# A change to a kernel

A Trainium2 kernel in Tile. Each change is traced through the code before it is run; then its result is given, and at the end why.

## The inputs

The reference program's inputs, by name, type and shape:

~~~text
L0_attn_u: float32 [4, 1024, 256]
L0_attn_in_proj_w: float32 [1288, 256]
L0_attn_conv_w: float32 [768, 1, 4]
L0_attn_conv_b: float32 [768]
L0_attn_dt_bias: float32 [8]
L0_attn_A_log: float32 [3, 8]
L0_attn_D: float32 [8]
L0_attn_norm_w: float32 [512]
L0_attn_out_proj_w: float32 [256, 512]
L0_ffn_gate_w: float32 [8, 256]
L0_ffn_gate_b: float32 [8]
L0_ffn_w1: float32 [8, 256, 352]
L0_ffn_b1: float32 [8, 352]
L0_ffn_w3: float32 [8, 256, 352]
L0_ffn_b3: float32 [8, 352]
L0_ffn_w2: float32 [8, 352, 256]
L0_ffn_b2: float32 [8, 256]
L0_ffn_sw1: float32 [256, 352]
L0_ffn_sb1: float32 [352]
L0_ffn_sw3: float32 [256, 352]
L0_ffn_sb3: float32 [352]
L0_ffn_sw2: float32 [352, 256]
L0_ffn_sb2: float32 [256]
~~~

## The kernel

This version passes the check below. Parts that the changes do not touch are left out, as marked.

~~~python
from contextlib import ExitStack
import concourse.bass as bass
import concourse.tile as tile
from concourse import mybir
from concourse.masks import make_identity
from concourse._compat import with_exitstack
F32 = mybir.dt.float32
I32 = mybir.dt.int32
ENG = mybir.EngineType
AF = mybir.ActivationFunctionType
ALU = mybir.AluOpType
AX = mybir.AxisListType
PSUM = bass.MemoryType.PSUM
P = 128
D = 256
KD = D // P
D_INNER = 512
N_STATE = 128
N_HEADS = 8
# ... lines 20 to 22 left out
CONV_DIM = D_INNER + 2 * N_STATE
NCC = CONV_DIM // P
NYC = D_INNER // P
D_PROJ = D_INNER + CONV_DIM + N_HEADS
E = 8
H = 352
HCH = [(0, 128), (128, 128), (256, 96)]
T = 512
NSUB = T // P
EPS = 1e-5
HCK = 3
HX = HCK * P
CUTS = (5, 7)
DX = D + 4
# ... lines 37 to 39 left out
C_CB = C_CW + NCC * D_CONV
C_NW = C_CB + NCC
C_ALL = C_NW + NYC
# ... lines 43 to 48 left out
def kernel_body(
    ctx: ExitStack,
    tc: tile.TileContext,
    u: bass.AP,
    in_wT: bass.AP,
    out_wT: bass.AP,
    gate_wT: bass.AP,
    cols: bass.AP,
# ... lines 57 to 62 left out
    sw2: bass.AP,
    b2: bass.AP,
    out: bass.AP,
):
    nc = tc.nc
    B, L, _ = u.shape
# ... lines 69 to 76 left out
    def pool_in(stack, name, bufs, **kw):
        return stack.enter_context(tc.tile_pool(name=name, bufs=bufs, **kw))
    const = pool_in(ctx, "const", 1)
    k1 = pool_in(ctx, "k1", 1)
    k2 = pool_in(ctx, "k2", 2)
    k3 = pool_in(ctx, "k3", 3)
    k4 = pool_in(ctx, "k4", 4)
    k6 = pool_in(ctx, "k6", 6)
    k12 = pool_in(ctx, "k12", 12)
    ps_m = pool_in(ctx, "ps_m", 3, space=PSUM)
    ps_h = pool_in(ctx, "ps_h", 2, space=PSUM)
    ps_p = pool_in(ctx, "ps_p", 2, space=PSUM)
    ps_z = pool_in(ctx, "ps_z", 1, space=PSUM)
    front, rest = ctx.enter_context(ExitStack()), ctx.enter_context(ExitStack())
    fx = [
        pool_in(front, "fx0", 1),
        pool_in(rest, "fx1", 1, side="right"),
    ]
    f1 = pool_in(front, "f1", 1)
    f2 = pool_in(rest, "f2", 2, side="right")
# ... lines 97 to 102 stand in the diff
    def tokens(x, at):
        b, hf = divmod(at, NHALF)
        return x[b, hf * T : (hf + 1) * T].rearrange("(c p) d -> p c d", p=P)
    def chunk_of(x, k):
        b, c = divmod(k, NHALF * NSUB)
        return x[b, c * P : (c + 1) * P]
    u_tiles = {}
    def load_u(at):
# ... lines 111 to 126 stand in the diff
    nc.gpsimd.memset(ones, 1.0)
    def triangle(name, base, step, channel):
        t = const.tile([P, P], F32, name=name)
        nc.gpsimd.affine_select(
            out=t, in_=ones, compare_op=ALU.is_ge, fill=0.0, base=base,
            pattern=[[step, P]], channel_multiplier=channel,
        )
        return t
    le = triangle("le", 0, 1, -1)
    gt = triangle("gt", -1, -1, 1)
    HH = N_HEADS // 2
    SH = [P, HH, P]
    ident4 = const.tile(SH, F32, name="ident4")
    nc.gpsimd.tensor_copy(ident4, bc(ident.unsqueeze(1), SH))
    mhalf = const.tile([P, 1], F32, name="mhalf")
    nc.gpsimd.memset(mhalf, -0.5)
    ea = const.tile([P, N_SCALES, N_HEADS], F32, name="ea")
# ... lines 144 to 146 left out
    a_neg = const.tile([P, N_HEADS], F32, name="a_neg")
    nc.vector.tensor_add(a_neg, ea[:, 0], ea[:, 1])
    nc.vector.tensor_add(a_neg, a_neg, ea[:, 2])
    nc.vector.tensor_scalar_mul(a_neg, a_neg, -1.0 / N_SCALES)
    daT = []
    for i in range(2):
        t = const.tile([NS, P], F32, name=f"daT{i}")
        nc.gpsimd.memset(t[:, 0:1], 0.0)
        daT.append(t)
    lt = triangle("lt", -1, 1, -1)
    rank = const.tile([P, E], F32, name="rank")
    for e in range(E):
        nc.gpsimd.memset(rank[:, e : e + 1], float(E - e))
    def counting(name, n):
        i = const.tile([P, n], I32, name=name + "_i")
        nc.gpsimd.iota(i, pattern=[[1, n]], base=0, channel_multiplier=0)
        f = const.tile([P, n], F32, name=name)
        nc.gpsimd.tensor_copy(f, i)
        return f
# ... lines 166 to 184 stand in the diff
                for c, (h0, hn) in enumerate(HCH):
                    col = c0 + e * 3 + c
                    nc.sync.dma_start(
# ... lines 188 to 212 stand in the diff
            many = (w1, w3)[w]
            nc.sync.dma_start(
                out=w13[:, e, :, w], in_=many[e].rearrange("(k p) h -> p k h", p=P)
            )
            hold["base"] = k2.tile([P, H], F32, tag="base", name=f"base_{e}_{w}")
            nc.sync.dma_start(out=hold["base"], in_=many[e][0].partition_broadcast(P))
            if w == 1:
                nc.sync.dma_start(out=w2_sb[2][: H - 2 * P, e], in_=w2[e][2 * P : H])
        def less_row_0():
            nc.vector.tensor_tensor(
                w13[:, e, :, w], w13[:, e, :, w],
                bc(hold["base"].unsqueeze(1), [P, KD, H]), ALU.subtract,
            )
        put(place, load)
        put(place + 14.9, less_row_0)
        if w == 1:
            put(place + 17.0, first_biases, lambda w, h0, hn: w13[0:1, e, 0, w, h0 : h0 + hn], e)
    hid = []
    for i in range(3):
        t = const.tile([P, HX], F32, name=f"hid{i}")
        nc.gpsimd.memset(t[:, H:], 0.0)
        nc.gpsimd.memset(t[:, H : H + 1], 1.0)
        hid.append(t)
    pad = const.tile([P, DX], F32, name="pad")
    nc.gpsimd.memset(pad, 0.0)
    numbers = const.tile([P, NCHUNK + 1], I32, name="numbers")
    nc.gpsimd.iota(numbers, pattern=[[P, NCHUNK + 1]], base=0, channel_multiplier=1)
    token_no = const.tile([P, NCHUNK], F32, name="token_no")
# ... lines 241 to 243 left out
    accd = [tc.dram_tile((NTOK + P, D), F32, name=f"acc{j}") for j in range(2)]
    dad = [tc.dram_tile((NS, P), F32, name=f"dad{t}") for t in range(NTILE)]
    def clear_rest():
        nc.sync.dma_start(
            out=xs[E * ROWS :].rearrange("(j p) d -> p j d", p=P),
            in_=bc(pad.unsqueeze(1), [P, E - 1, DX]),
        )
        nc.sync.dma_start(out=accd[0][NTOK:], in_=pad[:, :D])
    def clear_sum(j):
        n = (NTOK // P + 1) // 3
        nc.sync.dma_start(
            out=accd[1][j * n * P : (j + 1) * n * P].rearrange("(j p) d -> p j d", p=P),
            in_=bc(pad[:, :D].unsqueeze(1), [P, n, D]),
        )
    def rsqrt(x):
        nc.gpsimd.tensor_scalar(x, x, EPS, None, ALU.add)
        nc.gpsimd.tensor_tensor(x, x, bc(mhalf, list(x.shape)), ALU.pow)
    SLOT = 16.4
    def ok(k):
        return 0 <= k < NCHUNK
    tile_state = [{} for _ in range(NTILE)]
    chunk_state = [{} for _ in range(NCHUNK)]
    def by_head(t):
        return t.rearrange("p (c h) -> p c h", h=N_HEADS)
    def head_row(ap):
# ... lines 269 to 275 stand in the diff
            st["uT"] = f2.tile([P, KD, T], F32, tag="uT", name=f"uT_{at}")
            u_sb = u_tiles.pop(at)
            for k in range(KD):
                pt = bank(ps_p, "pp", f"ptu_{at}_{k}")
                for i in range(NSUB):
                    nc.tensor.transpose(
                        pt[:, i * P : (i + 1) * P], u_sb[:, i, k * P : (k + 1) * P], ident
                    )
# ... lines 284 to 299 stand in the diff
                        pd[:, c * N_HEADS : (c + 1) * N_HEADS],
                        uT[:, k, c * P : (c + 1) * P],
                        win[:, k, D_PROJ - N_HEADS :],
                        start=(k == 0),
                        stop=(k == KD - 1),
                    )
        def begin():
            x = st["dt_x"] = small("dt_x")
            nc.vector.tensor_tensor(
                by_head(x), by_head(st["pd"][:, :NS]), head_row(rows_sb[:, R_DTB:R_ALOG]),
                ALU.add,
            )
            w = st["dt_w"] = small("dt_w")
            nc.vector.scalar_tensor_tensor(w, x, -1.0, x, ALU.mult, ALU.min)
        def exponential():
            nc.scalar.activation(st["dt_w"], st["dt_w"], AF.Exp)
        def series():
            w, x = st["dt_w"], st["dt_x"]
            s = small("dt_s")
            nc.vector.tensor_scalar_add(s, w, 2.0)
            nc.vector.reciprocal(s, s)
            nc.vector.tensor_mul(s, s, w)
            q = small("dt_q")
            nc.vector.tensor_mul(q, s, s)
            acc = small("dt_acc")
            nc.vector.tensor_scalar_mul(acc, q, 1.0 / 17)
            for n in (15, 13, 11, 9, 7, 5, 3):
                nc.vector.scalar_tensor_tensor(acc, acc, 1.0 / n, q, ALU.add, ALU.mult)
            nc.vector.scalar_tensor_tensor(acc, acc, 1.0, s, ALU.add, ALU.mult)
            nc.vector.tensor_scalar_max(x, x, 0.0)
            dt = small("dt")
            nc.vector.scalar_tensor_tensor(dt, acc, 2.0, x, ALU.mult, ALU.add)
# ... lines 332 to 346 stand in the diff
        def exponentials():
            da, pc = daT[at % 2], st["pc"]
            nc.scalar.activation(da[:, 1:], pc[:NS, 3 * NS + 1 : 3 * NS + P], AF.Exp)
            nc.sync.dma_start(out=dad[at], in_=da)
            dec = st["dec"] = k2.tile([P, 3 * NS], F32, tag="dec", name=f"dec_{at}")
            nc.scalar.activation(dec, pc[:, : 3 * NS], AF.Exp)
# ... lines 353 to 361 stand in the diff
        w = cols_sb[:, C_CW:C_CB].rearrange("p (c j) -> p c j", j=D_CONV)
        corr = k1.tile([P, NCC, n], F32, tag="corr", name=f"corr_{at}")
        part = k1.tile([P, NCC, n], F32, tag="part", name=f"part_{at}")
        for j in range(n):
            dst = corr if j == 0 else part
            nc.gpsimd.tensor_tensor(
                dst[:, :, : n - j], tail[:, :, j:], bc(w[:, :, j : j + 1], [P, NCC, n - j]),
                ALU.mult,
            )
            if j > 0:
                nc.gpsimd.tensor_add(
# ... lines 373 to 379 stand in the diff
        hold = {}
# ... lines 381 to 387 stand in the diff
                    win[:, k, D_INNER + c * P : D_INNER + (c + 1) * P],
                    st["uT"][:, k],
                    start=(k == 0),
                    stop=(k == KD - 1),
                )
        def this():
            nc.scalar.activation(
                st["xbc"][:, c], hold["pp"], AF.Identity,
                bias=cols_sb[:, C_CB + c : C_CB + c + 1],
                scale=cols_sb[:, cw + D_CONV - 1 : cw + D_CONV],
            )
        def before(j):
            o = D_CONV - 1 - j
            cv = st["xbc"][:, c]
            nc.vector.scalar_tensor_tensor(
                cv[:, o:], hold["pp"][:, : T - o], cols_sb[:, cw + j : cw + j + 1], cv[:, o:],
                ALU.mult, ALU.add,
            )
        def ends():
            cv = st["xbc"][:, c]
            if hf == 0:
                nc.vector.tensor_copy(tail[:, c], hold["pp"][:, T - D_CONV + 1 :])
            else:
                nc.vector.tensor_add(
                    cv[:, : D_CONV - 1], cv[:, : D_CONV - 1], st["corr"][:, c]
                )
        def silu():
            nc.scalar.activation(st["xbc"][:, c], st["xbc"][:, c], AF.Silu)
        put(s, project)
        put(s + 1.75, this)
# ... lines 418 to 424 stand in the diff
    def at_of(k):
        at, i = divmod(k, NSUB)
        return tile_state[at], slice(i * P, (i + 1) * P), i * N_HEADS
    def per_head(t, h0):
        return bc(t[:, h0 : h0 + N_HEADS].unsqueeze(2), HP)
    stats = {}
    def stat_of(k):
        if k not in stats:
            stats[k] = k6.tile([P, 3], F32, tag="stat", name=f"stat_{k}")
        return stats[k]
    hstate = {}
    PER = NHALF * NSUB
    def moments(mv, x, n):
        st = k2.tile([P, 6], F32, tag="bn", name=f"bn_{n}")
        nc.vector.bn_stats(st, x)
        nc.vector.bn_aggr(mv, st)
    def gate(k):
        ch = chunk_state[k]
        def project():
            st, tok, _ = at_of(k)
            pz = ch["pz"] = bank(ps_z, "pz", f"pz_{k}")
            for j in range(KD):
                nc.tensor.matmul(
                    pz, st["uT"][:, j, tok], win[:, j, :D_INNER],
                    start=(j == 0), stop=(j == KD - 1),
                )
        def silu():
            nc.scalar.activation(ch["pz"], ch["pz"], AF.Silu)
        return {"pz": project, "sz": silu}
    def decays(k):
        ch = chunk_state[k]
        at, i = divmod(k, NSUB)
        def load(j):
            h0 = i * N_HEADS + j * HH
            da = ch[f"da{j}"] = f3.tile([P, HH * P], F32, tag="da", name=f"da_{k}_{j}")
            nc.sync.dma_start(
                out=da,
                in_=dad[at][h0 : h0 + HH].rearrange("h t -> (h t)").partition_broadcast(P),
            )
        def scan(j):
            el = ch[f"el{j}"] = k4.tile([P, HH * P], F32, tag="el", name=f"el_{k}_{j}")
# ... lines 466 to 468 left out
        return {
            "da0": lambda: load(0), "da1": lambda: load(1),
            "scan0": lambda: scan(0), "scan1": lambda: scan(1),
        }
    def turn_x(k):
        ch = chunk_state[k]
        st, tok, h0 = at_of(k)
        def new(tag, pool=k2):
            ch[tag] = pool.tile([P, D_INNER], F32, tag=tag, name=f"{tag}_{k}")
            return ch[tag]
        def turn():
            xbc = st["xbc"]
            bT = xbc[:, NYC, tok]
            ch["cT"] = xbc[:, NYC + 1, tok]
            pb = ch["pb"] = bank(ps_m, "ps", f"pb_{k}")
            nc.tensor.transpose(pb[:, :P], bT, ident)
            nc.tensor.matmul(pb[:, P : 2 * P], bT, ch["cT"], start=True, stop=True)
            px = ch["px"] = bank(ps_m, "ps", f"px_{k}")
            for c in range(NYC):
                nc.tensor.transpose(px[:, c * P : (c + 1) * P], xbc[:, c, tok], ident)
        def b():
            ch["b"] = k2.tile([P, P], F32, tag="b_sb", name=f"b_{k}")
            nc.scalar.copy(ch["b"], ch["pb"][:, :P])
        def x():
            nc.scalar.copy(new("x"), ch["px"])
        def xdt():
            nc.vector.tensor_tensor(
                heads(new("xdt")), heads(ch["px"]), per_head(st["dt"], h0), ALU.mult
            )
        def product(j):
            m = ch[f"el{j}"].rearrange("p (h t) -> p h t", h=HH)
            nc.vector.tensor_tensor(
                m, m, bc(ch["pb"][:, P : 2 * P].unsqueeze(1), SH), ALU.mult
            )
        def skip():
            nc.gpsimd.tensor_tensor(
                heads(new("y", k3)), heads(ch["x"]),
                bc(rows_sb[:, R_D:R_GB].unsqueeze(2), HP), ALU.mult,
            )
        def xw():
            nc.gpsimd.tensor_tensor(
                heads(new("xw")), heads(ch["x"]), per_head(st["dts"], h0), ALU.mult
            )
        return {
            "px": turn, "b": b, "x": x, "xdt": xdt, "skip": skip, "xw": xw,
            "el0": lambda: product(0), "el1": lambda: product(1),
        }
    def within(k):
        ch = chunk_state[k]
        def sums():
            py = ch["py"] = bank(ps_m, "ps", f"py_{k}")
            for h in range(N_HEADS):
                hd = slice(h * HEADDIM, (h + 1) * HEADDIM)
                m = ch[f"el{h // HH}"][:, h % HH * P : (h % HH + 1) * P]
                nc.tensor.matmul(py[:, hd], m, ch["xdt"][:, hd], start=True, stop=True)
        def add():
            nc.vector.tensor_add(ch["y"], ch["y"], ch["py"])
        return {"py": sums, "y_py": add}
    def across(k):
        ch = chunk_state[k]
        st, tok, h0 = at_of(k)
        first, last = k % PER == 0, k % PER == PER - 1
        def fade():
            h_new = ch["h"] = k2.tile([P, D_INNER], F32, tag="h", name=f"h_{k}")
            nc.gpsimd.tensor_tensor(
                heads(h_new), heads(hstate["h"]), per_head(st["dec"], 2 * NS + h0), ALU.mult
            )
        def before():
            pi = ch["pi"] = bank(ps_m, "ps", f"pi_{k}")
            nc.tensor.matmul(pi, ch["cT"], hstate["h"], start=True, stop=True)
        def scale():
            yi = ch["yi"] = k1.tile([P, D_INNER], F32, tag="yi", name=f"yi_{k}")
            for h in range(N_HEADS):
                hd = slice(h * HEADDIM, (h + 1) * HEADDIM)
                nc.scalar.activation(
                    yi[:, hd], ch["pi"][:, hd], AF.Copy,
                    scale=st["dec"][:, h0 + h : h0 + h + 1],
# ... lines 546 to 548 left out
        def state():
            pst = ch["pst"] = bank(ps_m, "ps", f"pst_{k}")
            nc.tensor.matmul(pst, ch["b"], ch["xw"], start=True, stop=True)
        def on():
            if not first:
                nc.vector.tensor_add(ch["h"], ch["h"], ch["pst"])
            else:
                ch["h"] = k2.tile([P, D_INNER], F32, tag="h", name=f"h_{k}")
                nc.vector.tensor_copy(ch["h"], ch["pst"])
            hstate["h"] = ch["h"]
        def square():
            nc.scalar.activation(
                ch["xdt"], ch["y"], AF.Square, scale=D_INNER**-0.5,
                accum_out=stat_of(k)[:, 0:1],
            )
        def gated():
            nc.vector.tensor_mul(ch["xw"], ch["y"], ch["pz"])
# ... lines 566 to 573 left out
    def mix_out(k):
        ch = chunk_state[k]
        def turn():
            pt = ch["pt"] = bank(ps_m, "ps", f"pt_{k}")
            for c in range(NYC):
                nc.tensor.transpose(
                    pt[:, c * P : (c + 1) * P], ch["xw"][:, c * P : (c + 1) * P], ident
                )
        def yT():
            ch["yT"] = k2.tile([P, D_INNER], F32, tag="yT", name=f"yT_{k}")
            nc.scalar.copy(ch["yT"], ch["pt"])
        def project():
            po = ch["pmo"] = bank(ps_m, "ps", f"pmo_{k}")
            for c in range(NYC):
                nc.tensor.matmul(
                    po[:, :D], ch["yT"][:, c * P : (c + 1) * P], wout[:, c],
                    start=(c == 0), stop=(c == NYC - 1),
                )
        def load():
            x1 = ch["x1"] = k12.tile([P, DX], F32, tag="x1", name=f"x1_{k}")
            nc.sync.dma_start(out=x1[:, :D], in_=chunk_of(u, k))
        def add():
            x1 = ch["x1"][:, :D]
            nc.vector.scalar_tensor_tensor(
                x1, ch["pmo"][:, :D], stat_of(k)[:, 0:1], x1, ALU.mult, ALU.add
            )
            moments(stat_of(k + 1)[:, 1:3], x1, f"a_{k}")
        return {"pt": turn, "yT": yT, "pmo": project, "load_x1": load, "x1": add}
    def deviations(k):
        def roots():
# ... lines 604 to 608 left out
            shift = stats[f"shift_{k}"] = k2.tile([P, 1], F32, tag="shift", name=f"shift_{k}")
            nc.gpsimd.tensor_scalar(shift, st[:, 1:2], st[:, 2:3], -1.0, ALU.mult, ALU.mult)
        def scale():
            x1 = chunk_state[k - 1]["x1"][:, :D]
# ... lines 613 to 616 left out
    def turn_x1(k):
        ch = chunk_state[k]
        def turn():
            pt = ch["ptx"] = bank(ps_m, "ps", f"ptx_{k}")
            for j in range(KD):
# ... lines 622 to 624 left out
        def copy():
            x1T = ch["x1T"] = k3.tile([P, KD, P], F32, tag="x1T", name=f"x1T_{k}")
            nc.scalar.copy(x1T.rearrange("p k t -> p (k t)"), ch["ptx"][:, :D])
# ... lines 628 to 631 left out
    def block(name, hold, weights, ps=(ps_m, "ps"), logits=None):
        def first(w):
            pw = hold[f"ph{w}"] = bank(ps_h, "ph", f"ph_{name}_{w}")
            for k in range(KD):
                rhs = weights(w, k)
                nc.tensor.matmul(
                    pw[:, : rhs.shape[-1]], hold["xT"][:, k], rhs,
                    start=(k == 0), stop=(k == KD - 1),
                )
        def h1():
            hold["h1"] = k2.tile([P, H], F32, tag="h1", name=f"h1_{name}")
            nc.scalar.copy(hold["h1"], hold["ph0"][:, :H])
        def product():
            hold["hid"] = hid[n_blocks[0] % len(hid)]
            n_blocks[0] += 1
            nc.vector.tensor_mul(hold["hid"][:, :H], hold["h1"], hold["ph1"][:, :H])
            if logits:
                logits(hold["ph1"])
        def silu():
            t = hold["hid"]
            nc.scalar.activation(t[:, :H], t[:, :H], AF.Silu)
        def turn():
            pt = hold["pt"] = bank(ps_m, "ps", f"pt_{name}")
            for c in range(HCK):
# ... lines 656 to 658 left out
        def hT():
            hold["hT"] = k2.tile([P, HX], F32, tag="hT", name=f"hT_{name}")
            nc.scalar.copy(hold["hT"], hold["pt"][:, :HX])
        def second():
            po = hold["po"] = bank(*ps, f"po_{name}")
            for c in range(HCK):
                nc.tensor.matmul(
                    po[:, :D], hold["hT"][:, c * P : (c + 1) * P], weights(None, c),
                    start=(c == 0), stop=(c == HCK - 1),
                )
        return {
            "ph0": lambda: first(0), "ph1": lambda: first(1), "h1": h1, "hid": product,
            "silu": silu, "pt_h": turn, "hT": hT, "po": second,
        }
    def shared(k):
        ch = chunk_state[k]
        at, i = divmod(k, NSUB)
        def weights(w, c):
            if w is None:
                return sw2_sb[:, c]
            return sw13[:, c, :H] if w == 0 else sw13[:, c, H:]
        def logits(ph):
            st = tile_state[at]
            if i == 0:
                st["logit"] = k2.tile([P, NSUB, E], F32, tag="logit", name=f"logit_{at}")
            nc.vector.tensor_copy(st["logit"][:, i], ph[:, H : H + E])
        hold = {}
        d = block(f"s_{k}", hold, weights, logits=logits)
# ... lines 687 to 690 left out
        def acc():
            t = k4.tile([P, D], F32, tag="yb", name=f"acc_{k}")
            nc.vector.tensor_add(t, ch["x1"][:, :D], hold["po"][:, :D])
            ins = nc.sync.dma_start(out=accd[0][k * P : (k + 1) * P], in_=t).ins
            if not early_tile(at):
                apart(ins, "late tokens", "early sums")
# ... lines 697 to 699 left out
    def route(at, s, gap=None):
# ... lines 701 to 703 left out
        def t(tag, shape=SE):
            r[tag] = k1.tile(shape, F32, tag=f"r_{tag}", name=f"r_{tag}_{at}")
            return r[tag]
        def greatest(x):
            m = t("m", [P, NSUB])
            nc.vector.tensor_reduce(m, x, AX.X, ALU.max)
            return bc(m.unsqueeze(2), SE)
        def begin():
            logit = tile_state[at]["logit"]
            nc.vector.tensor_tensor(t("score"), logit, greatest(logit), ALU.subtract)
        def exponential():
            nc.scalar.activation(r["score"], r["score"], AF.Exp)
        def first_of_greatest(x, only):
            sel = t("sel")
            nc.vector.tensor_tensor(sel, x, greatest(x), ALU.is_equal)
            nc.vector.tensor_tensor(sel, sel, bc(rank.unsqueeze(1), SE), ALU.mult)
            nc.vector.tensor_tensor(only, sel, greatest(sel), ALU.is_equal)
        def choose():
# ... lines 722 to 725 left out
            nc.vector.tensor_tensor(score, score, bc(sm.unsqueeze(2), SE), ALU.mult)
            left = t("left")
            nc.vector.tensor_tensor(
                left, score, bc(rows_sb[:, R_GB:R_ALL].unsqueeze(1), SE), ALU.add
# ... lines 730 to 738 left out
        def count():
# ... lines 740 to 742 left out
            run = r["run"] = k2.tile(
# ... lines 744 to 754 left out
        def rows():
            pr = r["pr"] = bank(ps_m, "ps", f"pr_{at}")
# ... lines 757 to 764 left out
        def pick():
            row = t("row")
            nc.vector.tensor_tensor(
                row, r["pr"][:, : NSUB * E].rearrange("p (i e) -> p i e", e=E),
                bc(eoff.unsqueeze(1), SE), ALU.add,
# ... lines 770 to 773 left out
            for n, of in enumerate(
                (row.unsqueeze(2), r["score"].unsqueeze(2), rank.unsqueeze(1).unsqueeze(1))
            ):
                nc.vector.tensor_tensor(pk, r["oh"], bc(of, S2E), ALU.mult)
                nc.vector.tensor_reduce(two[:, n], pk, AX.X, ALU.add)
            idx = k2.tile([P, NSUB * 2], I32, tag="r_idx", name=f"r_idx_{at}")
            nc.vector.tensor_copy(idx, two[:, 0].rearrange("p i j -> p (i j)"))
            tile_state[at]["idx"] = idx
        def information():
            two = r["two"]
            info = k2.tile([P, NSUB, DX - D], F32, tag="r_info", name=f"r_info_{at}")
# ... lines 785 to 789 left out
        if gap is None:
# ... lines 791 to 799 left out
        for place, f in zip(
            where,
            (begin, exponential, choose, choose_second, count, rows, pick, information),
        ):
            put(place, f)
# ... lines 805 to 810 left out
    def scatter(k):
        at, i = divmod(k, NSUB)
        idx, x1 = tile_state[at]["idx"], chunk_state[k]["x1"]
        nc.gpsimd.tensor_copy(x1[:, D:], tile_state[at]["info"][:, i])
# ... lines 815 to 826 left out
    def number(ap, engine, most):
        return nc.values_load(
            ap, engines=[engine], min_val=0, max_val=most,
# ... lines 830 to 833 left out
    def t_of(tag, shape, dtype=F32):
        tabs[tag] = k1.tile(shape, dtype, tag=f"t_{tag}", name=f"t_{tag}")
        return tabs[tag]
    def count_of(c):
        NJ = c * NSUB
        def rows():
            pn = bank(ps_m, "ps", f"pn_{c}")
            nc.tensor.matmul(pn[:, :E], ones, counts[c], start=True, stop=True)
            nc.vector.tensor_copy(t_of(f"n{c}", [P, E]), pn[:, :E])
        def blocks(which):
# ... lines 844 to 848 left out
            nc.vector.tensor_tensor(
                big, bc(n.unsqueeze(2), [P, E, NJ]), bc(no.unsqueeze(1), [P, E, NJ]), op
# ... lines 851 to 855 left out
    row_no = const.tile([P, NCHUNK + 1], F32, name="row_no")
    nc.gpsimd.tensor_scalar(row_no, block_no[:, : NCHUNK + 1], float(P), None, ALU.mult)
    def places(tag, b0, b1, end, step, ex_step, n):
        m = b1 - b0
        SM = [P, m, n]
        past, what = (
            k1.tile([P, 10 * 4 * E], F32, tag=f"t_{of}", name=f"t_{of}_{tag}")[:, : m * n]
# ... lines 863 to 866 left out
        def which():
            nc.vector.tensor_tensor(
                past, bc(block_no[:, b0:b1].unsqueeze(2), SM), bc(end.unsqueeze(1), SM),
                ALU.is_ge,
            )
            nc.vector.tensor_tensor(what, past, bc(step.unsqueeze(1), SM), ALU.mult)
        def rows():
# ... lines 874 to 877 left out
            if ex_step is not None:
                nc.vector.tensor_tensor(past, past, bc(ex_step.unsqueeze(1), SM), ALU.mult)
# ... lines 880 to 885 left out
    def first_table(s, gap):
# ... lines 887 to 899 left out
        for i, f in zip((2, 3, 3), places("1", 0, EARLY, end, step, None, E)):
            put(s + i * gap, f)
        put(s + 4 * gap, blocks, "need")
    def last_table(s, gap):
# ... lines 904 to 917 left out
        def ends():
            n = 4 * E
            running(end, length.rearrange("p a b -> p (a b)"), n)
            base = t_of("base", [P, n + 1])
            nc.vector.tensor_sub(
                base[:, :n], begun.rearrange("p a b -> p (a b)"), end
            )
            nc.vector.tensor_add(
                base[:, :n], base[:, :n], length.rearrange("p a b -> p (a b)")
            )
            nc.vector.scalar_tensor_tensor(
                base[:, :n].rearrange("p (a b) -> p a b", b=E),
                base[:, :n].rearrange("p (a b) -> p a b", b=E), float(P),
                bc(eoff.unsqueeze(1), [P, 4, E]), ALU.mult, ALU.add,
            )
            nc.vector.tensor_scalar(
                base[:, n:], end[:, n - 1 :], -float(P), float(E * ROWS), ALU.mult, ALU.add
            )
            nc.vector.tensor_sub(step, base[:, 1:], base[:, :n])
# ... lines 937 to 958 left out
        for i, b0 in enumerate(range(EARLY, NB, 10)):
            for f in places(
                f"2_{b0}", b0, min(b0 + 10, NB), end, step,
# ... lines 962 to 964 left out
    def open_experts():
        front.close()
        late["w2"] = pool_in(ctx, "bw", 1)
        for c in range(2):
            w2_sb[c] = late["w2"].tile([P, E, D], F32, name=f"w2_{c}")
            for e0 in range(0, E, 4):
                nc.scalar.dma_start(
                    out=w2_sb[c][:, e0 : e0 + 4],
                    in_=w2[e0 : e0 + 4, c * P : (c + 1) * P].rearrange("e p d -> p e d"),
                )
    def open_finish():
        rest.close()
        late["b"] = pool_in(ctx, "b6", 6, side="right")
    def chosen(b):
        n = f"c_{b}"
        hold = {}
        def load():
            xg = hold["xg"] = k12.tile([P, DX], F32, tag="x1", name=f"xg_{n}")
            at = number(tabs["row_i"][0:1, b : b + 1], ENG.SP, E * ROWS + (E - 2) * P)
            ins = nc.sync.dma_start(out=xg, in_=xs[bass.ds(at, P), :]).ins
            if b < EARLY:
                apart(ins, "early blocks", "late rows")
# ... lines 987 to 989 left out
        def turn():
            pt = hold["px"] = bank(ps_p, "pp", f"px_{n}")
            for k in range(KD):
# ... lines 993 to 995 left out
        def xT():
            xT = hold["xT"] = k3.tile([P, KD, P], F32, tag="x1T", name=f"xgT_{n}")
            nc.vector.tensor_copy(xT.rearrange("p k t -> p (k t)"), hold["px"][:, :D])
            nc.vector.memset(xT[0:1, 0], 1.0)
        def weight():
# ... lines 1001 to 1004 left out
            nc.vector.tensor_scalar(
                wt, xg[:, D + 2 : D + 3], tabs["ex"][:, b : b + 1], xg[:, D : D + 1],
                ALU.is_equal, ALU.mult,
            )
            nc.vector.tensor_add(wt, wt, xg[:, D + 1 : D + 2])
        def weights(w, k):
            one = hold["one"]
            ap = w2_sb[k][:, one] if w is None else w13[:, one, k, w]
            return ap.rearrange("p e h -> p (e h)")
        def yb():
            hold["yb"] = k4.tile([P, D], F32, tag="yb", name=f"yb_{n}")
            nc.scalar.activation(
                hold["yb"], hold["po"][:, :D], AF.Copy, scale=hold["wt"]
            )
        def add():
# ... lines 1020 to 1025 left out
            if b < EARLY:
                apart(s.ins, "early sums", "late tokens")
        return {
            **block(n, hold, weights, (ps_p, "pp")), "load": load, "which": which, "px": turn, "xT": xT,
            "weight": weight, "yb": yb, "add": add,
        }
    def finish(k):
        n = f"{k}"
        hold = {}
# ... lines 1035 to 1037 left out
        def load(j):
            x = hold[j] = late["b"].tile([P, 2, D], F32, tag=f"fin{j}", name=f"fin_{n}_{j}")
            nc.sync.dma_start(out=x, in_=of(accd[j]))
        def add():
            nc.vector.tensor_add(hold[0], hold[0], hold[1])
        def mean():
            mv = hold["mv"] = late["b"].tile([P, 2, 2], F32, tag="mv", name=f"mv_{n}")
            for c in range(2):
                moments(mv[:, c], hold[0][:, c], f"b_{n}_{c}")
# ... lines 1047 to 1054 left out
        def norm():
            x, mv = hold[0], hold["mv"]
            for c in range(2):
# ... lines 1058 to 1061 left out
                else:
                    nc.vector.tensor_scalar(
                        x[:, c], x[:, c], mv[:, c, 0:1], mv[:, c, 1:2], ALU.subtract, ALU.mult
# ... lines 1065 to 1069 left out
        return {"load": load, "add": add, "mean": mean, "root": root, "norm": norm}
    CHUNK = {
# ... lines 1072 to 1075 left out
        "da0": (-2, 9.0), "da1": (-2, 5.0), "scan0": (-1, 2.7), "scan1": (-2, 13.7),
        "px": (-1, 7.9), "b": (-1, 8.8), "x": (-1, 9.0), "el0": (-1, 8.8), "xdt": (-1, 9.4),
        "el1": (-1, 10.0), "skip": (-1, 10.2), "xw": (-1, 11.2),
        "ph0": (2, 5.5), "ph1": (2, 6.7), "h1": (2, 7.6), "hid": (2, 8.0), "silu": (2, 9.7),
        "pt": (0, 11.7), "yT": (0, 12.5), "pz": (-1, 12.1), "sz": (-1, 14.6),
        "pt_h": (2, 13.9), "hT": (2, 14.3), "pmo": (0, 14.2), "po": (2, 15.9),
        "roots": (0, 8.9), "norm": (0, 13.2),
    }
    BLOCK = {
        "load": -9.0, "which": -2.0, "px": -2.2, "xT": -1.1, "weight": -0.6, "ph0": 0.0,
        "h1": 1.3, "ph1": 1.5, "hid": 2.8, "silu": 3.4, "pt_h": 5.4, "hT": 5.8, "po": 7.1,
        "yb": 8.5, "add": 9.0,
    }
    FINISH = {"add": 4.4, "mean": 4.6, "root": 6.2, "norm": 8.8}
    GAP = 4.2
    END = NCHUNK * SLOT
    begins = [k * SLOT + 1.8 for k in range(NCHUNK - NSUB, NCHUNK)]
    line = [END + GAP * n for n in range(NB)]
    of_shared = {NCHUNK - 2: line.pop(2), NCHUNK - 1: line.pop(4)}
    begins += line
    SHARED = {
        "ptx": -1.5, "x1T": -1.2, "one": -0.9, "ph0": 0.0, "h1": 1.3, "ph1": 1.5, "hid": 2.8,
        "silu": 3.4, "pt_h": 5.4, "hT": 5.8, "po": 7.1, "acc": 8.5,
    }
    for k in range(NCHUNK + 1):
        ps = deviations(k)
        if ok(k):
            for f in (gate, decays, turn_x, within, across, mix_out, turn_x1, shared):
                ps.update(f(k))
        for name, f in ps.items():
            slot, place = CHUNK[name]
            place += (k + slot) * SLOT
            if k in of_shared and name in SHARED:
                place = of_shared[k] + SHARED[name]
# ... lines 1110 to 1125 stand in the diff
    n_first = 0
    for k in range(NCHUNK):
        at, i = divmod(k, NSUB)
        s = k * SLOT
        if i < 3:
            for j in range(2):
                if at + 1 < NTILE:
                    channels(at + 1, 2 * i + j, s + (2.0, 8.7)[j])
        elif at + 2 < NTILE:
            turn_u(at + 2, s + 2.0)
            steps(at + 2, s + 4.65)
        if i == 1 and at + 2 < NTILE:
            put(s, load_u, at + 2)
        if k % NSUB == 0 and at + 1 < NTILE:
            step_decays(at + 1, s + 10.35 + (SLOT if at == 0 else 0.0))
        if i < 3 and k >= 3 and n_first < 2 * E:
            load_first(n_first // 2, n_first % 2, s)
            n_first += 1
    for at in range(1, NTILE, NHALF):
        put((at - 1) * NSUB * SLOT - 0.5, carry, at)
    for at in range(NTILE):
# ... lines 1147 to 1156 left out
    after = of_shared[NCHUNK - 1] + GAP + 0.2
# ... lines 1158 to 1163 left out
    put(END, open_finish)
    for b in range(NB):
        for name, f in chosen(b).items():
            put(begins[b] + BLOCK[name], f)
    def finish_at(k, b, then=0.0):
        ps = finish(k)
        for n in (b, b + 1):
            put(begins[n] + 14.0, ps["load"], n % 2)
        for name, place in FINISH.items():
            put(begins[b + 1] + 14.0 + then + place, ps[name])
    begins.append(begins[-1] + GAP)
    ready = [2 * T * c // P + E - 2 for c in CUTS]
    for i in range(10):
        finish_at(2 * i, ready[0] + int(1.6 * i))
    for i in range(4):
        finish_at(NSUB * CUTS[0] + 2 * i, ready[1] + int(1.5 * i))
# ... lines 1180 to 1192 stand in the diff
    from concourse.bass_utils import run_bass_kernel_spmd as run
    a = {k: np.asarray(v) for k, v in inputs.items()}
    m = {k[len("L0_attn_"):]: v for k, v in a.items() if k.startswith("L0_attn_")}
    f = {k[len("L0_ffn_"):]: v for k, v in a.items() if k.startswith("L0_ffn_")}
    def hidden_cols(many, one):
        v = np.concatenate([many, one[None]], 0)
        v = np.pad(v, ((0, 0), (0, len(HCH) * P - H)))
        return v.reshape(E + 1, len(HCH), P).transpose(2, 0, 1).reshape(P, -1)
    def chunk_cols(v):
        return v.reshape(-1, P, v.shape[-1]).transpose(1, 0, 2).reshape(P, -1)
    cols = np.concatenate(
        [
            hidden_cols(f["b1"], f["sb1"]),
            hidden_cols(f["b3"], f["sb3"]),
            chunk_cols(m["conv_w"].reshape(CONV_DIM, D_CONV)),
# ... lines 1208 to 1212 left out
    rows = np.concatenate([m["dt_bias"], m["A_log"].reshape(-1), m["D"], f["gate_b"]])
    ins = {
        "u": m["u"],
        "in_wT": m["in_proj_w"].T,
        "out_wT": m["out_proj_w"].T,
        "gate_wT": f["gate_w"].T,
        "cols": cols,
# ... lines 1220 to 1225 left out
        "sw2": f["sw2"],
        "b2": np.concatenate([f["b2"], f["sb2"][None]], 0),
    }
    nc = bacc.Bacc("TRN2", target_bir_lowering=False, num_devices=1)
    arrays, args = {}, []
    for name, v in ins.items():
        v = np.ascontiguousarray(v)
        arrays[f"in_{name}_dram"] = v
        args.append(
            nc.dram_tensor(
                f"in_{name}_dram", v.shape, mybir.dt.from_np(v.dtype), kind="ExternalInput"
            ).ap()
        )
    args.append(nc.dram_tensor("out_dram", m["u"].shape, F32, kind="ExternalOutput").ap())
    with tile.TileContext(nc) as tc:
        kernel_body(tc, *args)
    r = run(nc, [arrays], core_ids=[0])
    return r.results[0]["out_dram"]
~~~

## The check

Each version is built for the chip and then run in the instruction-level simulator with its race detector on. The run must end, and the outputs must be finite and agree with the reference within bounds. A version can fail by a data race, a semaphore race, a deadlock, NaN or inf, wrong values, a read of memory that it has not written, or a refusal by the build. The simulator fills memory that was never written with NaN and refuses most reads of bytes that still belong to an earlier tile. Tile gives a tile its slot at its first write; tiles of one tag take their slots in the order in which the code first writes them, while other ready work may be reordered; a deadlock over slots is found when the kernel is built. The race detector takes semaphore waits and drains, with what follows from them, as order. Queue order serves between TensorE's matmuls and transposes, except in the row-tile case below; on another engine it does not order a compute instruction's write after an earlier compute instruction's read, whatever the distance. It also counts as data races, when nothing orders them, two engines on one PSUM bank and 32-partition quadrant, reads included; two matmuls from different row tiles of one tiling mode into one bank and quadrant; and two Pool instructions in which different Q7 cores both read or both write the same 16 partitions, the cores being counted from each operand's start partition. A wait on an engine's compute instruction covers its earlier compute instructions. Most reads of SBUF or PSUM bytes last written under another tensor's name are refused, padding included.

## Change 1, to the kernel above

~~~diff
--- before.py
+++ after.py
@@ -97,6 +97,7 @@
     f3 = pool_in(rest, "f3", 3, side="right")
     def bc(ap, shape):
         return ap.to_broadcast(shape)
+    ctx.enter_context(tc.manual_schedule())
     pieces = []
     def put(place, f, *args):
         pieces.append((place, len(pieces), f, args))
@@ -111,16 +112,30 @@
         u_sb = f1.tile([P, NSUB, D], F32, tag="u", name=f"u_{at}")
         nc.sync.dma_start(out=u_sb, in_=tokens(u, at))
         u_tiles[at] = u_sb
-    load_u(0)
+    u_tiles[0] = f1.tile([P, NSUB, D], F32, tag="u", name="u_0")
+    for i in range(NSUB):
+        (nc.sync, nc.scalar)[i // 2].dma_start(out=u_tiles[0][:, i], in_=chunk_of(u, i))
     win = const.tile([P, KD, D_PROJ], F32, name="win")
-    for k in range(KD):
-        nc.scalar.dma_start(out=win[:, k, :], in_=in_wT[k * P : (k + 1) * P, :])
     rows_sb = const.tile([P, R_ALL], F32, name="rows_sb")
+    cols_sb = const.tile([P, C_ALL], F32, name="cols_sb")
+    wout = const.tile([P, NYC, D], F32, name="wout")
+    in_w = in_wT.rearrange("(k p) d -> p k d", p=P)
+    def load_win(engine, c0, c1):
+        engine.dma_start(out=win[:, :, c0:c1], in_=in_w[:, :, c0:c1])
+    load_win(nc.scalar, D_INNER, D_INNER + 2 * P)
+    load_win(nc.sync, D_INNER + CONV_DIM, D_PROJ)
+    nc.scalar.dma_start(out=cols_sb, in_=cols)
     nc.sync.dma_start(out=rows_sb, in_=rows.partition_broadcast(P))
-    cols_sb = const.tile([P, C_ALL], F32, name="cols_sb")
-    nc.sync.dma_start(out=cols_sb, in_=cols)
-    wout = const.tile([P, NYC, D], F32, name="wout")
-    nc.scalar.dma_start(out=wout, in_=out_wT.rearrange("(c p) d -> p c d", p=P))
+    for c in (2, 4):
+        load_win(nc.sync, D_INNER + c * P, D_INNER + (c + 2) * P)
+    load_win(nc.sync, 0, D_INNER)
+    def load_wout():
+        nc.sync.dma_start(out=wout, in_=out_wT.rearrange("(c p) d -> p c d", p=P))
+    def scale_wout():
+        for c in range(NYC):
+            nc.vector.tensor_scalar_mul(
+                wout[:, c], wout[:, c], cols_sb[:, C_NW + c : C_NW + c + 1]
+            )
     ident = const.tile([P, P], F32, name="ident")
     make_identity(nc, ident)
     ones = const.tile([P, P], F32, name="ones")
@@ -166,19 +181,16 @@
     block_no = counting("block_no", NB)
     eoff = const.tile([P, E], F32, name="eoff")
     nc.gpsimd.tensor_scalar(eoff, block_no[:, :E], float(ROWS), None, ALU.mult)
-    for c in range(NYC):
-        nc.vector.tensor_scalar_mul(
-            wout[:, c], wout[:, c], cols_sb[:, C_NW + c : C_NW + c + 1]
-        )
     HG = 2 * H + E
     sw13 = const.tile([P, KD, HG], F32, name="sw13")
     sw2_sb = const.tile([P, HCK, D], F32, name="sw2_sb")
     w13 = const.tile([P, E, KD, 2, H], F32, name="w13")
     w2_sb = [None, None, const.tile([P, E, D], F32, name="w2_2")]
     nc.gpsimd.memset(w2_sb[2][H - 2 * P :], 0.0)
-    nc.sync.dma_start(
-        out=w2_sb[2][H - 2 * P : H - 2 * P + 1], in_=b2[:E].unsqueeze(0)
-    )
+    def load_b2():
+        nc.sync.dma_start(
+            out=w2_sb[2][H - 2 * P : H - 2 * P + 1], in_=b2[:E].unsqueeze(0)
+        )
     def first_biases(at, e):
         with nc.allow_non_contiguous_dma(reason="704 biases of an expert"):
             for w, c0 in enumerate((C_B1, C_B3)):
@@ -188,25 +200,37 @@
                         out=at(w, h0, hn),
                         in_=cols[:hn, col : col + 1].rearrange("p c -> c p"),
                     )
-    def load_shared():
+    def load_shared(place):
+        def part(w, src, base):
+            n = src.shape[-1]
+            x = sw13[:, :, w * H : w * H + n]
+            def load():
+                nc.sync.dma_start(out=x, in_=src.rearrange("(k p) h -> p k h", p=P))
+                base[w] = k2.tile([P, H], F32, tag="base", name=f"base_s_{w}")
+                nc.sync.dma_start(out=base[w][:, :n], in_=src[0].partition_broadcast(P))
+            def less_row_0():
+                nc.vector.tensor_tensor(
+                    x, x, bc(base[w][:, :n].unsqueeze(1), [P, KD, n]), ALU.subtract
+                )
+            put(place + 8.0 * w, load)
+            put(place + 8.0 * w + 11.0, less_row_0)
+        def second():
+            nc.gpsimd.memset(sw2_sb[H - 2 * P :, HCK - 1], 0.0)
+            nc.sync.dma_start(
+                out=sw2_sb[:, 0:2], in_=sw2[0 : 2 * P].rearrange("(c p) d -> p c d", p=P)
+            )
+            nc.sync.dma_start(out=sw2_sb[: H - 2 * P, 2], in_=sw2[2 * P : H])
+            nc.sync.dma_start(
+                out=sw2_sb[H - 2 * P : H - 2 * P + 1, HCK - 1], in_=b2[E : E + 1]
+            )
+        base = {}
         for w, src in enumerate((sw1, sw3, gate_wT)):
-            n = src.shape[-1]
-            part = sw13[:, :, w * H : w * H + n]
-            nc.sync.dma_start(out=part, in_=src.rearrange("(k p) h -> p k h", p=P))
-            base = k2.tile([P, H], F32, tag="base", name=f"base_s_{w}")
-            nc.sync.dma_start(out=base[:, :n], in_=src[0].partition_broadcast(P))
-            nc.vector.tensor_tensor(
-                part, part, bc(base[:, :n].unsqueeze(1), [P, KD, n]), ALU.subtract
-            )
-        nc.gpsimd.memset(sw2_sb[H - 2 * P :, HCK - 1], 0.0)
-        nc.sync.dma_start(
-            out=sw2_sb[:, 0:2], in_=sw2[0 : 2 * P].rearrange("(c p) d -> p c d", p=P)
+            part(w, src, base)
+        put(place + 20.0, second)
+        put(
+            place + 28.0, first_biases,
+            lambda w, h0, hn: sw13[0:1, 0, w * H + h0 : w * H + h0 + hn], E,
         )
-        nc.sync.dma_start(out=sw2_sb[: H - 2 * P, 2], in_=sw2[2 * P : H])
-        nc.sync.dma_start(
-            out=sw2_sb[H - 2 * P : H - 2 * P + 1, HCK - 1], in_=b2[E : E + 1]
-        )
-        first_biases(lambda w, h0, hn: sw13[0:1, 0, w * H + h0 : w * H + h0 + hn], E)
     def load_first(e, w, place):
         hold = {}
         def load():
@@ -269,7 +293,7 @@
         return bc(ap.unsqueeze(1), [P, NSUB, N_HEADS])
     def bank(pool, tag, name):
         return pool.tile([P, T], F32, tag=tag, name=name)
-    def turn_u(at, s):
+    def turn_u(at, s, places=(0.0, 1.0, 1.6)):
         st = tile_state[at]
         pts = []
         def begin():
@@ -284,16 +308,16 @@
                 pts.append(pt)
         def out_of(k):
             nc.scalar.copy(st["uT"][:, k], pts[k])
-        put(s, begin)
-        put(s + 1.0, out_of, 0)
-        put(s + 1.6, out_of, 1)
-    def steps(at, s):
+        put(s + places[0], begin)
+        put(s + places[1], out_of, 0)
+        put(s + places[2], out_of, 1)
+    def steps(at, s, places=(0.0, 1.9, 3.2, 6.8), ps=(ps_p, "pp")):
         st = tile_state[at]
         def small(tag, n=NS):
             return k2.tile([P, n], F32, tag=tag, name=f"{tag}_{at}")
         def project():
             uT = st["uT"]
-            pd = st["pd"] = bank(ps_p, "pp", f"pd_{at}")
+            pd = st["pd"] = bank(*ps, f"pd_{at}")
             for c in range(NSUB):
                 for k in range(KD):
                     nc.tensor.matmul(
@@ -332,15 +356,13 @@
             a = small("a")
             nc.vector.tensor_tensor(by_head(a), by_head(dt), head_row(a_neg), ALU.mult)
             st.update(dt=dt, a=a)
-        put(s, project)
-        put(s + 1.9, begin)
-        put(s + 3.2, exponential)
-        put(s + 6.8, series)
-    def step_decays(at, s):
+        for place, f in zip(places, (project, begin, exponential, series)):
+            put(s + place, f)
+    def step_decays(at, s, places=(0.0, 3.3, 7.5), ps=(ps_p, "pp")):
         st = tile_state[at]
         def sums():
             a = st["a"]
-            pc = st["pc"] = bank(ps_p, "pp", f"pc_{at}")
+            pc = st["pc"] = bank(*ps, f"pc_{at}")
             nc.tensor.transpose(pc[:NS, 3 * NS : 3 * NS + P], a, ident)
             for i, m in enumerate((le, gt, ones)):
                 nc.tensor.matmul(pc[:, i * NS : (i + 1) * NS], m, a, start=True, stop=True)
@@ -353,9 +375,8 @@
         def weights():
             dts = st["dts"] = k2.tile([P, NS], F32, tag="dts", name=f"dts_{at}")
             nc.vector.tensor_mul(dts, st["dt"], st["dec"][:, NS : 2 * NS])
-        put(s, sums)
-        put(s + 3.3, exponentials)
-        put(s + 7.5, weights)
+        for place, f in zip(places, (sums, exponentials, weights)):
+            put(s + place, f)
     tail = k1.tile([P, NCC, D_CONV - 1], F32, name="tail")
     def carry(at):
         n = D_CONV - 1
@@ -373,7 +394,7 @@
                     corr[:, :, : n - j], corr[:, :, : n - j], part[:, :, : n - j]
                 )
         tile_state[at]["corr"] = corr
-    def channels(at, c, s):
+    def channels(at, c, s, silu_at=None, ps=(ps_p, "pp")):
         st = tile_state[at]
         hf = at % NHALF
         cw = C_CW + c * D_CONV
@@ -381,7 +402,7 @@
         def project():
             if c == 0:
                 st["xbc"] = fx[at % 2].tile([P, NCC, T], F32, tag="xbc", name=f"xbc_{at}")
-            pp = hold["pp"] = bank(ps_p, "pp", f"pp_{at}_{c}")
+            pp = hold["pp"] = bank(*ps, f"pp_{at}_{c}")
             for k in range(KD):
                 nc.tensor.matmul(
                     pp,
@@ -418,7 +439,7 @@
         for j in range(D_CONV - 1):
             put(s + 2.6 + 0.7 * j, before, j)
         put(s + 4.7, ends)
-        put(s + (5.0 if c % 2 == 0 else 5.9), silu)
+        put(s + (5.0 if c % 2 == 0 else 5.9) if silu_at is None else silu_at, silu)
     HP = [P, N_HEADS, HEADDIM]
     def heads(t):
         return t.rearrange("p (h d) -> p h d", h=N_HEADS)
@@ -1110,16 +1131,20 @@
             elif k == NCHUNK:
                 place = of_shared[k - 1] + {"roots": -6.0, "norm": -4.0}[name]
             put(place, f)
-    turn_u(0, -100.0)
-    channels(0, 0, -98.0)
-    steps(0, -96.0)
-    for c in range(1, NCC):
-        channels(0, c, -94.0 + 5 * c)
-    step_decays(0, -85.5)
-    put(-65.0, load_u, 1)
-    turn_u(1, -5.0)
-    put(-2.0, load_shared)
-    put(-1.9, clear_rest)
+    H2 = (ps_h, "ph")
+    turn_u(0, -25.0)
+    channels(0, 0, -20.9, -11.0)
+    steps(0, -19.2, (0.0, 1.9, 2.4, 2.7), H2)
+    for c, s in zip(range(1, NCC), (-17.4, -15.7, -14.0, -10.0, -8.3)):
+        channels(0, c, s, max(s + 5.0, -10.9), H2 if c in (2, 4) else (ps_p, "pp"))
+    step_decays(0, -12.4, (0.0, 0.9, 6.0), H2)
+    put(-20.0, load_u, 1)
+    turn_u(1, -5.5)
+    put(-12.0, load_wout)
+    put(14.0, scale_wout)
+    put(-3.0, load_b2)
+    put(-2.9, clear_rest)
+    load_shared(2.0)
     for j in range(3):
         put((2 + j) * SLOT, clear_sum, j)
     steps(1, 4.65)
@@ -1180,13 +1205,8 @@
     for i in range(2):
         finish_at(NSUB * CUTS[1] + 2 * i, NB - 2, 2.0 * i)
     pieces.sort(key=lambda p: p[:2])
-    for place, _, f, args in pieces:
-        if place < 0:
-            f(*args)
-    with tc.manual_schedule():
-        for place, _, f, args in pieces:
-            if place >= 0:
-                f(*args)
+    for _, _, f, args in pieces:
+        f(*args)
 def kernel(**inputs):
     import numpy as np
     import concourse.bacc as bacc
~~~

### Trace

1. Hunks in order.
- Hunk 1: enters `tc.manual_schedule()` for the whole body, before setup.
- Hunk 2: `u_0` is loaded in four chunks on two queues; `win` is split by column ranges; `wout` load and scaling become functions.
- Hunks 3, 4: the scaling leaves setup; `load_b2` and `load_shared` become placed pieces, using `base` (k2).
- Hunks 5 to 9: `turn_u`, `steps`, `step_decays` and `channels` take place lists, a PSUM pool (`pp` or `ph`), or both.
- Hunk 10: new places for tile 0, from -25.0 to about -3.3, where they were -100 to about -63.
- Hunk 11: all pieces run in sorted order under the manual schedule.

2. `u_0` and `win`. `(nc.sync, nc.scalar)[i // 2]` with i = 0..3 gives sync, sync, scalar, scalar; `chunk_of(u, i)` is rows i*128 to i*128+127 of batch 0, the same tokens as `tokens(u, 0)` read with `(c p)`. For `win`: columns 512:768, 1280:1288, 768:1024, 1024:1280, 0:512. D_PROJ = 512 + 768 + 8 = 1288, so every column is written. Both KD blocks ride in one transfer. This closes.

3. `wout`. Load at -12.0, `scale_wout` at 14.0, first reader `pmo` of k = 0 at 0 + 14.2. `cols_sb` is loaded in setup. 14.0 precedes 14.2 in the sort, so the scaled value is read.

4. `load_shared(2.0)`. Loads at 2, 10, 18; subtractions at 13, 21, 29; `second` at 22; biases at 30. Does `base` fit two slots? The third load at 18 takes slot 0, whose reader ran at 13. `x` and `n` are locals of `part`, so each closure keeps its own. Row 0 becomes zero at 13 and 21 and receives biases at 30. First reader: `ph0` of k = 0 at 2 * 16.4 + 5.5 = 38.3. Then `load_first` begins at k = 4, place 65.6, after 29. Order holds.

5. `load_b2` at -3.0 follows the setup memset of `w2_sb[2][96:]`; `clear_rest` at -2.9 reads `pad`, zeroed in setup. Their readers come much later.

6. PSUM `ph` for tile 0: pd -19.2 (read at -17.3), c2 -15.7 (last read -11.0), pc -12.4 (takes pd's slot, read at -11.5), c4 -10.0 (takes the slot of pc or c2). These fit.
`pp`: pt0 and pt1 at -25.0 (read by -23.4), c0 -20.9 (last -16.2), c1 -17.4 (last -12.7), c3 -14.0 (last -9.3), c5 -8.3 (last -3.6), then `turn_u(1, -5.5)` takes two. Its second bank needs the slot of c5, whose remaining VectorE reads are issued at -5.0, -4.3 and -3.6, after the transposes, or the slot of its own first bank, which ScalarE reads at -4.5. Is that a cycle? TensorE would wait on VectorE or ScalarE, and the printed c5 reads do not need the new transposes. Whether the manual schedule lets the later pieces go ahead is not printed; this stays a possible slot deadlock, not a shown one.

7. Now the consumers of tile 0, whose places did not move. The loop has `place += (k + slot) * SLOT`, then only the `of_shared` and `k == NCHUNK` cases, then `put(place, f)`. `put` appends the place as given, so nothing clamps k = 0. With SLOT = 16.4:
- da1: -32.8 + 5.0 = -27.8
- da0: -32.8 + 9.0 = -23.8
- scan1: -32.8 + 13.7 = -19.1
- scan0: -16.4 + 2.7 = -13.7
- px: -16.4 + 7.9 = -8.5
- b: -7.6, x: -7.4, xdt: -7.0

8. Who writes what `da1` reads? Its source is `dad[at][h0 : h0 + HH]`, a DRAM tile. The only printed writer is `nc.sync.dma_start(out=dad[at], in_=da)` inside `exponentials`. That is now at -12.4 + 0.9 = -11.5. Formerly it was -85.5 + 3.3 = -82.2, ahead of -27.8. After the change the very first piece in the sort is da1 of chunk 0 at -27.8, and da0 follows at -23.8; both are traced before any write of `dad[0]`. Tile derives dependencies from access history, so a read traced earlier gets no edge from a later write; the later write would instead wait for the read. For k = 1, da1 is at -11.4, just after -11.5, and is in order. So chunk 0 alone is wrong here, on both halves.

9. A second reader: `turn` of chunk 0 at -8.5 transposes `xbc[:, NYC, tok]` (channel group 4) and multiplies with `xbc[:, NYC + 1, tok]` (group 5). Group 4 has s = -10.0: project -10.0, `this`, its first write, at -8.25, silu at max(-5.0, -10.9) = -5.0. Group 5 has s = -8.3: project -8.3, first write -6.55, silu -3.3. Both first writes come after -8.5. `xbc_0` itself has bytes from group 0 at -19.15, so the tile holds a slot, but groups 4 and 5 are unwritten when TensorE reads them. Groups 0 to 3 have silu at -11.0, -10.9, -10.7 and -9.0 and are fine. Formerly the last group ran at s = -69.

10. Does anything else rescue these? A middle chunk, k = 4 of tile 1: da1 at 65.6 - 27.8 = 37.8, while `step_decays(1, 26.75)` writes `dad[1]` at 30.05; good. Last tile chunks follow the same unchanged spacing. Only the preamble was compressed below the lead that chunk 0 needs. Other chunk 0 reads: `dts` by `xw` at -5.2 after -6.4; `pz` at -4.3 after `uT` at -23.4; `dt` after -16.5. Those hold.

11. Weighing. Certain on every schedule: the read of `dad[0]` at -27.8 and -23.8 ahead of its only write at -11.5, and the read of `xbc` groups 4 and 5 at -8.5 ahead of their first writes. The first is met earliest, as a read of memory never written. Less likely: the builder reports it as a slot deadlock or refusal, or the `pp` wait of step 6 stops the build. The forecast is a refused read of unwritten memory.

Verdict before the run: it reads memory that it has not written, or goes out of bounds (chance of passing: 4 in 100).

### Result

The version produced NaN or inf.

~~~text
NonfiniteError: dad0_189 has 65536 nan elements, 100%
~~~

## Trying a fix

Step 8 found this: `dad0` is `dad[0]`, and the 65536 NaN elements are one half's four heads, 4 * 128, broadcast to 128 partitions. Moving tile 0's preparation 17.0 earlier as one block supplies the order, and also cures step 9's `xbc` reads.

~~~diff
--- before.py
+++ after.py
@@ -1133,10 +1133,10 @@
             put(place, f)
     H2 = (ps_h, "ph")
-    turn_u(0, -25.0)
-    channels(0, 0, -20.9, -11.0)
-    steps(0, -19.2, (0.0, 1.9, 2.4, 2.7), H2)
-    for c, s in zip(range(1, NCC), (-17.4, -15.7, -14.0, -10.0, -8.3)):
-        channels(0, c, s, max(s + 5.0, -10.9), H2 if c in (2, 4) else (ps_p, "pp"))
-    step_decays(0, -12.4, (0.0, 0.9, 6.0), H2)
+    turn_u(0, -42.0)
+    channels(0, 0, -37.9, -28.0)
+    steps(0, -36.2, (0.0, 1.9, 2.4, 2.7), H2)
+    for c, s in zip(range(1, NCC), (-34.4, -32.7, -31.0, -27.0, -25.3)):
+        channels(0, c, s, max(s + 5.0, -27.9), H2 if c in (2, 4) else (ps_p, "pp"))
+    step_decays(0, -29.4, (0.0, 0.9, 6.0), H2)
     put(-20.0, load_u, 1)
     turn_u(1, -5.5)
~~~

`dad[0]` is now written at -28.5, before the first read at -27.8, and the last SiLU of `xbc_0` stands at -20.3, before `turn` at -8.5. The block keeps its internal order, so its PSUM rings still fit; the last read of channel group 5's bank, at -20.6, now precedes `turn_u(1, -5.5)`. The remaining risk is a fault in the left-out chunk places or in the setup, now under the manual schedule. Chance of passing: 85 in 100.

The patched version passed the check.

The pass confirms the order of `dad[0]`; it did not isolate the order of `xbc_0` or any single place, and the patched version was not run on a chip. The patch cures the fault: every write of both now precedes its printed reader. It keeps the shortened block, now from -42.0 to -20.3, but gives up its interleaving with chunk 0's scans at -19.1 and -13.7. The printed lines show no other place to mend.

## Why change 1 failed

Tile follows the code's order: a read traced before its only writer gets no wait for it, by the order of the pieces, and here the read of `dad[0]`, a DRAM tile, meets the simulator's stated NaN fill. Before the change, the writer's place at -82.2 protected the loads.

A chip would be harmed too (not run): the loads would take whatever DRAM held, and chunk 0's decays would be wrong.

The trace in hindsight. The cause was right, but its form was not: step 11 expected "a refused read of unwritten memory", while the run read the NaN fill and reported non-finite data. Step 8 decided it.

Step 1 is false at "Hunk 10" and "Hunk 11": these are the 12th and 13th of 13, and "Hunks 5 to 9" are 5 to 11.

Step 8's "the very first piece in the sort" rests on left-out `CHUNK` lines. Step 6's `pp` doubt is closed by the failing run itself: a slot deadlock is found at the build, and that version reached the simulator.

Step 9's second fault was not reported by any run. In the patched version its first writes, at -25.25 and -23.55, and both SiLU pieces precede `turn` at -8.5.

To carry over. When a preamble is compressed in a schedule sorted by place numbers, compute the place of every look-ahead piece of the first chunk, DRAM reads included, and compare it with the new place of every write whose data it needs.
